# Start-up reordering: patch-row loads moved from the patch phase into the attention phase, first-group QKV blocks reordered with an earlier first score, weight preparation placed after the first patch normalisation

A Trainium2 kernel in raw Bass, reviewed for correctness before it was run.

## The reference

~~~python
import numpy as np
import jax
import jax.numpy as jnp
def _softmax(x, axis=-1):
    return jax.nn.softmax(x, axis=axis)
def _gelu(x):
    return jax.nn.gelu(x, approximate=True)
def _silu(x):
    return jax.nn.silu(x)
def _sigmoid(x):
    return jax.nn.sigmoid(x)
def _layernorm(x, axis=-1, eps=1e-05):
    m = jnp.mean(x, axis=axis, keepdims=True)
    v = jnp.var(x, axis=axis, keepdims=True)
    return (x - m) / jnp.sqrt(v + eps)
def _scatter_add(tgt, idx, src, axis=0):
    return tgt.at[idx].add(src)
def _segment_sum(src, seg, n):
    return jax.ops.segment_sum(src, seg, n)
kernel_name = 'mk_early_fusion_d1_tok_img1024_r4_8daf4b'
def setup_inputs(seed: int=0):
    np.random.seed(seed)
    _w = jnp.asarray
    def _rec_inputs():
        import jax
        import jax.numpy as jnp
        _rk = jax.random.key(seed)
        x = -0.00016672 + 0.999947 * jax.random.normal(jax.random.fold_in(_rk, 1), (32, 3, 96, 96), jnp.float32)
        txt = 0.00140885 + 1.4139 * jax.random.normal(jax.random.fold_in(_rk, 2), (32, 32, 256), jnp.float32)
        return (x, txt)
    x, txt = _rec_inputs()
    def _L0_tok_setup():
        import jax, jax.numpy as jnp
        import numpy as np
        B, C, H, W = (64, 3, 96, 96)
        P = 16
        NP = H // P * (W // P)
        PD = C * P * P
        ED = 256
        NCLS = 1
        def _layernorm(x, g, b, eps=1e-05):
            mu = jnp.mean(x, axis=-1, keepdims=True)
            var = jnp.mean(jnp.square(x - mu), axis=-1, keepdims=True)
            return (x - mu) * jax.lax.rsqrt(var + eps) * g + b
        key = jax.random.key(seed)
        ks = jax.random.split(key, 8)
        x = jax.random.normal(ks[0], (B, C, H, W), dtype=jnp.float32)
        ln1_g = jnp.ones((PD,), jnp.float32)
        ln1_b = jnp.zeros((PD,), jnp.float32)
        W_proj = jax.random.normal(ks[1], (PD, ED), jnp.float32) / np.sqrt(PD)
        b_proj = jnp.zeros((ED,), jnp.float32)
        ln2_g = jnp.ones((ED,), jnp.float32)
        ln2_b = jnp.zeros((ED,), jnp.float32)
        cls_token = jax.random.normal(ks[2], (1, NCLS, ED), jnp.float32)
        pos_emb = jax.random.normal(ks[3], (1, NP + NCLS, ED), jnp.float32)
        return {'x': x, 'ln1_g': ln1_g, 'ln1_b': ln1_b, 'W_proj': W_proj, 'b_proj': b_proj, 'ln2_g': ln2_g, 'ln2_b': ln2_b, 'cls_token': cls_token, 'pos_emb': pos_emb}
    _L0_tok_all = _L0_tok_setup()
    _L0_tok_in = {k: v for k, v in _L0_tok_all.items() if k in ('ln1_g', 'ln1_b', 'W_proj', 'b_proj', 'ln2_g', 'ln2_b', 'cls_token', 'pos_emb')}
    del _L0_tok_all
    def _L0_attn_setup():
        import jax, jax.numpy as jnp
        import numpy as np
        B, S, D = (2, 512, 256)
        H, P = (16, 64)
        NUM_OUT = 256
        key = jax.random.key(seed)
        ks = jax.random.split(key, 9)
        sc = 0.05
        return {'x': jax.random.normal(ks[0], (B, S, D), jnp.float32), 'q_w': jax.random.normal(ks[1], (H, P, D), jnp.float32) * sc, 'q_b': jax.random.normal(ks[2], (H, 1, P), jnp.float32) * sc, 'k_w': jax.random.normal(ks[3], (H, P, D), jnp.float32) * sc, 'k_b': jax.random.normal(ks[4], (H, 1, P), jnp.float32) * sc, 'v_w': jax.random.normal(ks[5], (H, P, D), jnp.float32) * sc, 'v_b': jax.random.normal(ks[6], (H, 1, P), jnp.float32) * sc, 'l_w': jax.random.normal(ks[7], (NUM_OUT, P * H), jnp.float32) * sc, 'l_b': jax.random.normal(ks[8], (1, NUM_OUT), jnp.float32) * sc}
    _L0_attn_all = _L0_attn_setup()
    _L0_attn_in = {k: v for k, v in _L0_attn_all.items() if k in ('q_w', 'q_b', 'k_w', 'k_b', 'v_w', 'v_b', 'l_w', 'l_b')}
    del _L0_attn_all
    def _L0_ffn_setup():
        import jax, jax.numpy as jnp
        import numpy as np
        import math
        N_EXP = 8
        TOP_K = 2
        CAPACITY_FACTOR = 1.25
        def _capacity(num_tokens):
            cap = math.floor(TOP_K * CAPACITY_FACTOR * num_tokens / N_EXP)
            cap += cap % 2
            return int(cap)
        key = jax.random.key(seed)
        k1, k2, k3, k4 = jax.random.split(key, 4)
        B, C, d = (4, 256, 256)
        x = jax.random.normal(k1, (B, C, d), dtype=jnp.float32)
        w_g = jax.random.normal(k2, (d, N_EXP), dtype=jnp.float32) * 0.02
        c_fc = jax.random.normal(k3, (N_EXP, d, 4 * d), dtype=jnp.float32) * 0.02
        c_proj = jax.random.normal(k4, (N_EXP, 4 * d, d), dtype=jnp.float32) * 0.02
        return {'x': x, 'w_g': w_g, 'c_fc': c_fc, 'c_proj': c_proj}
    _L0_ffn_all = _L0_ffn_setup()
    _L0_ffn_in = {k: v for k, v in _L0_ffn_all.items() if k in ('w_g', 'c_fc', 'c_proj')}
    del _L0_ffn_all
    return {'x': x, 'txt': txt, 'L0_tok_ln1_g': _L0_tok_in['ln1_g'], 'L0_tok_ln1_b': _L0_tok_in['ln1_b'], 'L0_tok_W_proj': _L0_tok_in['W_proj'], 'L0_tok_b_proj': _L0_tok_in['b_proj'], 'L0_tok_ln2_g': _L0_tok_in['ln2_g'], 'L0_tok_ln2_b': _L0_tok_in['ln2_b'], 'L0_tok_cls_token': _L0_tok_in['cls_token'], 'L0_tok_pos_emb': _L0_tok_in['pos_emb'], 'L0_attn_q_w': _L0_attn_in['q_w'], 'L0_attn_q_b': _L0_attn_in['q_b'], 'L0_attn_k_w': _L0_attn_in['k_w'], 'L0_attn_k_b': _L0_attn_in['k_b'], 'L0_attn_v_w': _L0_attn_in['v_w'], 'L0_attn_v_b': _L0_attn_in['v_b'], 'L0_attn_l_w': _L0_attn_in['l_w'], 'L0_attn_l_b': _L0_attn_in['l_b'], 'L0_ffn_w_g': _L0_ffn_in['w_g'], 'L0_ffn_c_fc': _L0_ffn_in['c_fc'], 'L0_ffn_c_proj': _L0_ffn_in['c_proj']}
def reference(x, txt, L0_tok_ln1_g, L0_tok_ln1_b, L0_tok_W_proj, L0_tok_b_proj, L0_tok_ln2_g, L0_tok_ln2_b, L0_tok_cls_token, L0_tok_pos_emb, L0_attn_q_w, L0_attn_q_b, L0_attn_k_w, L0_attn_k_b, L0_attn_v_w, L0_attn_v_b, L0_attn_l_w, L0_attn_l_b, L0_ffn_w_g, L0_ffn_c_fc, L0_ffn_c_proj):
    import jax
    import jax.numpy as jnp
    def _L0_tok_ref(x, ln1_g, ln1_b, W_proj, b_proj, ln2_g, ln2_b, cls_token, pos_emb):
        import jax, jax.numpy as jnp
        import numpy as np
        B, C, H, W = (64, 3, 96, 96)
        P = 16
        NP = H // P * (W // P)
        PD = C * P * P
        ED = 256
        NCLS = 1
        def _layernorm(x, g, b, eps=1e-05):
            mu = jnp.mean(x, axis=-1, keepdims=True)
            var = jnp.mean(jnp.square(x - mu), axis=-1, keepdims=True)
            return (x - mu) * jax.lax.rsqrt(var + eps) * g + b
        b = x.shape[0]
        h, w = (H // P, W // P)
        patches = x.reshape(b, C, h, P, w, P)
        patches = patches.transpose(0, 2, 4, 3, 5, 1).reshape(b, h * w, P * P * C)
        z = _layernorm(patches, ln1_g, ln1_b)
        z = jnp.einsum('bnp,pe->bne', z, W_proj) + b_proj
        z = _layernorm(z, ln2_g, ln2_b)
        cls = jnp.broadcast_to(cls_token, (b, NCLS, ED))
        z = jnp.concatenate([cls, z], axis=1)
        z = z + pos_emb
        return z
    def _L0_attn_ref(x, q_w, q_b, k_w, k_b, v_w, v_b, l_w, l_b):
        import jax, jax.numpy as jnp
        import numpy as np
        B, S, D = (2, 512, 256)
        H, P = (16, 64)
        NUM_OUT = 256
        q = jnp.einsum('bsd,hpd->bhsp', x, q_w) + q_b
        k = jnp.einsum('bsd,hpd->bhsp', x, k_w) + k_b
        v = jnp.einsum('bsd,hpd->bhsp', x, v_w) + v_b
        scores = jnp.einsum('bhqp,bhkp->bhqk', q, k) / jnp.sqrt(jnp.float32(P))
        attn = jax.nn.softmax(scores, axis=2)
        ctx = jnp.einsum('bhqk,bhkp->bqhp', attn, v)
        concat = ctx.reshape(ctx.shape[0], ctx.shape[1], H * P)
        out = concat @ l_w.T + l_b
        return out
    def _L0_ffn_ref(x, w_g, c_fc, c_proj):
        import jax, jax.numpy as jnp
        import numpy as np
        import math
        N_EXP = 8
        TOP_K = 2
        CAPACITY_FACTOR = 1.25
        def _capacity(num_tokens):
            cap = math.floor(TOP_K * CAPACITY_FACTOR * num_tokens / N_EXP)
            cap += cap % 2
            return int(cap)
        B, C, d = x.shape
        T = B * C
        cap = _capacity(T)
        xt = x.reshape(T, d)
        logits = xt @ w_g
        top_v, top_i = jax.lax.top_k(logits, TOP_K)
        full = jnp.full_like(logits, -jnp.inf)
        full = full.at[jnp.arange(T)[:, None], top_i].set(top_v)
        probs = jax.nn.softmax(full, axis=-1)
        exp_mask = jax.nn.one_hot(top_i, N_EXP, dtype=jnp.int32)
        exp_mask = jnp.transpose(exp_mask, (1, 0, 2))
        exp_rank = jnp.cumsum(exp_mask.reshape(TOP_K * T, N_EXP), axis=0) - 1
        exp_rank = exp_rank.reshape(TOP_K, T, N_EXP)
        exp_mask = exp_mask * (exp_rank < cap).astype(jnp.int32)
        exp_rank = jnp.sum(exp_mask * exp_rank, axis=-1)
        exp_weights = exp_mask.astype(x.dtype) * probs[None]
        rank_oh = jax.nn.one_hot(exp_rank, cap, dtype=x.dtype)
        cb_weight = jnp.einsum('kte,ktc->tec', exp_weights, rank_oh)
        sec_mask = (cb_weight != 0).astype(x.dtype)
        exp_batches = jnp.einsum('tec,td->ecd', sec_mask, xt)
        h = jax.nn.gelu(jnp.einsum('ecd,edf->ecf', exp_batches, c_fc), approximate=False)
        exp_out = jnp.einsum('ecf,efd->ecd', h, c_proj)
        out = cb_weight.reshape(T, N_EXP * cap) @ exp_out.reshape(N_EXP * cap, d)
        return out.reshape(B, C, d)
    h = _L0_tok_ref(x, L0_tok_ln1_g, L0_tok_ln1_b, L0_tok_W_proj, L0_tok_b_proj, L0_tok_ln2_g, L0_tok_ln2_b, L0_tok_cls_token, L0_tok_pos_emb)
    h = jnp.concatenate([h, txt], axis=1)
    h = h + _L0_attn_ref(_layernorm(h, axis=-1), L0_attn_q_w, L0_attn_q_b, L0_attn_k_w, L0_attn_k_b, L0_attn_v_w, L0_attn_v_b, L0_attn_l_w, L0_attn_l_b)
    h = h + _L0_ffn_ref(_layernorm(h, axis=-1), L0_ffn_w_g, L0_ffn_c_fc, L0_ffn_c_proj)
    return h
_drawn_inputs = setup_inputs
def setup_inputs(seed=0):
    import zlib
    import numpy as np
    out = dict(_drawn_inputs(seed))
    spreads = {'L0_tok_ln1_g': (1.0, 0.2),
     'L0_tok_ln1_b': (0.0, 0.1),
     'L0_tok_b_proj': (0.0, 0.1),
     'L0_tok_ln2_g': (1.0, 0.2),
     'L0_tok_ln2_b': (0.0, 0.1)}
    factors = {'L0_attn_q_b': 8.0, 'L0_attn_k_b': 7.643}
    for name, (base, spread) in spreads.items():
        noise = np.random.default_rng([zlib.crc32(name.encode()), seed]).standard_normal(out[name].shape)
        drawn = base * np.exp(spread * noise) if base else spread * noise
        out[name] = jnp.asarray(drawn.astype(out[name].dtype))
    for name, factor in factors.items():
        out[name] = (out[name] * factor).astype(out[name].dtype)
    return out
~~~

## The kernel before

This version passed the check below.

Parts that the change does not touch are left out, as marked.

~~~python
from contextlib import ExitStack
import concourse.bass as bass
from concourse import mybir
F32 = mybir.dt.float32
F32R = mybir.dt.float32r
BF16 = mybir.dt.bfloat16
I32 = mybir.dt.int32
U32 = mybir.dt.uint32
ALU = mybir.AluOpType
ACT = mybir.ActivationFunctionType
AX = mybir.AxisListType.X
BATCH, SEQ, D = 32, 69, 256
NPATCH, NTXT, PD = 36, 32, 768
HEADS, HD = 16, 64
NEXP, FF, TOPK = 8, 1024, 2
TOKENS = BATCH * SEQ
CAP = TOPK * 5 * TOKENS // (4 * NEXP)
CAP += CAP % 2
EPS = 1e-5
SCALE = HD ** -0.5
KD = D // 128
KP = PD // 128
KF = FF // 128
PAIRS = HEADS // 2
PT = BATCH * NPATCH // 128
PIECES = range(2, 8)
PIECE = 3 * HEADS * HD // len(PIECES)
BPG = 4
GROUPS = BATCH // BPG
GT = BPG * SEQ
TPG = 3
TR = GT // TPG
TILES = GROUPS * TPG
NQKV = 3 * PAIRS
UNITS = 2 * BPG
UH = HEADS // 2
UP = UH // 2
ROW = D + 1 + NEXP
NSLOT = NEXP * CAP
XR = CAP // 6
XT = CAP // XR
HALVES = ((0, CAP // 2 + CAP // 2 % 2), (CAP // 2 + CAP // 2 % 2, CAP))
ROUTED = 28
FAR = 1 << 20
def runs(first, count):
    found = []
    for b in range(BPG):
# ... lines 48 to 54 left out
POS_RUNS = runs(0, 1 + NPATCH)
PATCH_RUNS = runs(1, NPATCH)
TEXT_RUNS = runs(1 + NPATCH, NTXT)
class Step:
    def __init__(self, i, k=None, span=1):
        self.i, self.k, self.span = i, k, span
    def of(self, f):
        if self.k is None:
            return f(self.i)
        return self.k * (f(self.i + self.span) - f(self.i)) + f(self.i)
def sweep(eng, body, n, head, tail, span):
    for i in range(head):
        body(Step(i))
    with eng.Fori(0, (n - head - tail) // span) as k:
        for i in range(head, head + span):
            body(Step(i, k, span))
    for i in range(n - tail, n):
        body(Step(i))
def wait(eng, sem, step, f):
    assert step.k is None or f(step.i) >= 0
    if step.k is not None or f(step.i) > 0:
        eng.wait_ge(sem, step.of(f))
def wait_apart(eng, sem, step, f):
    wait(eng, sem, step, f)
    if step.k is not None:
        eng.nop(nofuse=True)
def bank_uses():
    order = [("xt", 0, c) for c in range(KD)] + [("qkv", 0, c) for c in range(NQKV)]
    for g in range(GROUPS + 1):
        for u in range(UNITS):
            order += group_uses(g, u)
    return {use: (n % 2, n // 2 + 1) for n, use in enumerate(order)}
def qkv_of(u):
    first = (0, 0, 5, 8, 12, 15, 19, 22, NQKV)
    return range(first[u], first[u + 1])
def group_uses(g, u):
    uses = []
    if g >= 1:
        uses += {0: [("proj", g - 1, c) for c in range(KD)],
                 2: [("ytr", g - 1, 0), ("ytr", g - 1, 1)],
# ... lines 95 to 101 left out
def program(nc, patches, txt, ln1_g, ln1_b, w_proj, b_proj, ln2_g, ln2_b, cls, pos,
            w_qkv, b_qkv, w_l, b_l, w_g, c_fc, c_proj, ident_in, out):
    USE = bank_uses()
    z_dram = nc.dram_tensor("patch_rows", (PT * 128, D), F32, kind="Internal").ap()
    slots_dram = nc.dram_tensor("slot_rows", (NSLOT, ROW), F32, kind="Internal").ap()
    ctx = ExitStack()
    with ctx:
        def sb(name, shape, dt=F32, stack=ctx):
            return stack.enter_context(nc.sbuf_tensor(name, shape, dt))
        def sem(name):
            return ctx.enter_context(nc.semaphore(name))
        pair = [ctx.enter_context(nc.psum_tensor(f"pair{i}", [128, 2, 512], F32)) for i in range(2)]
        shared = [ctx.enter_context(nc.psum_tensor(f"shared{i}", [128, 512], F32)) for i in range(2)]
        vt_ps = ctx.enter_context(nc.psum_tensor("vt_ps", [128, 512], F32))
        ct_ps = ctx.enter_context(nc.psum_tensor("ct_ps", [128, 512], F32))
# ... lines 117 to 243 left out
            sem(n) for n in ("s_xe", "s_xe_hi", "s_xe_lo", "s_mid", "s_gelu", "s_act_hi", "s_act_lo", "s_y", "s_yrow", "s_added"))
        def use(kind, step, shift, c):
            bank = USE[(kind, step.i + shift, c)][0]
            return bank, lambda i: USE[(kind, i + shift, c)][1]
        def f32(ap):
            return ap.bitcast(F32)
        def piece(st):
            c = st.of(lambda i: (i - 2) * PIECE)
            return slice(c, c + PIECE) if st.k is None else bass.ds(c, PIECE)
        block = ctx.enter_context(nc.Block())
        @block.sync
        def _(sp):
            sp.dma_start(wp_raw, w_proj.rearrange("(k p) n -> p k n", p=128)).then_inc(s_wp, 16)
            sp.dma_start(patch[0], patches[0]).then_inc(s_patch[0], 16)
            sp.dma_start(ident[:, :], ident_in).then_inc(s_ident, 16)
            sp.dma_start(g1_sb[:, :], ln1_g).then_inc(s_small, 16)
            sp.dma_start(b1_sb[:, :], ln1_b).then_inc(s_small, 16)
            sp.dma_start(g2_sb[:, :], ln2_g.broadcast_to([128, D])).then_inc(s_small, 16)
            sp.dma_start(b2_sb[:, :], ln2_b.broadcast_to([128, D])).then_inc(s_small, 16)
            sp.dma_start(zb_sb[:, :], b_proj.broadcast_to([128, D])).then_inc(s_small, 16)
            sp.dma_start(patch[1], patches[1]).then_inc(s_patch[1], 16)
            sp.dma_start(bq_sb[:, :], b_qkv).then_inc(s_const, 16)
            sp.dma_start(bl_sb[:, :], b_l).then_inc(s_const, 16)
            sp.dma_start(wg_sb[:, :, :], w_g.rearrange("(k p) n -> p k n", p=128)).then_inc(s_const, 16)
            every = rows[:, :, 0:D].rearrange("p (g t) d -> p t g d", t=TPG)
            txt_seq = txt.rearrange("(g b) s d -> b s g d", b=BPG)
            for b in range(BPG):
                t, r = divmod(b * SEQ, TR)
                sp.dma_start(every[r:r + 1, t, :, :], cls.unsqueeze(1).broadcast_to([1, GROUPS, D])).then_inc(s_rest_rows, 16)
            for b, n, r, t, m in TEXT_RUNS:
                sp.dma_start(every[r:r + m, t, :, :], txt_seq[b, n:n + m, :, :]).then_inc(s_rest_rows, 16)
            sp.dma_start(wl_raw, w_l.rearrange("(k p) n -> p k n", p=128)).then_inc(s_wll, 16)
            sp.wait_ge(s_pool, 1)
            for _, n, r, t, m in POS_RUNS:
                sp.dma_start(pos_sb[r:r + m, t, :], pos[n:n + m, :]).then_inc(s_pos, 16)
            def load_rows(st, shift):
                g = st.of(lambda i: i + shift)
                for n in range(2):
                    wait_apart(sp, s_zdma[(st.i + shift + n) % 2], st, lambda i: 16 * ((i + shift + n) // 2 + 1))
                wait_apart(sp, s_rows[(st.i + shift) % 2], st, lambda i: 16 * len(PATCH_RUNS) * ((i + shift) // 2))
                for b, n, r, t, m in PATCH_RUNS:
                    sp.dma_start(rows[r:r + m, bass.ds(g * TPG + t, 1), 0:D],
                                 z_dram[bass.ds((g * BPG + b) * NPATCH + n, m), :].rearrange("(m o) d -> m o d", o=1))\
                      .then_inc(s_rows[(st.i + shift) % 2], 16)
            def stage_a(st):
                if st.i in PIECES:
                    w = piece(st)
                    sp.dma_start(wq_raw[:, :, w], w_qkv.rearrange("(k p) n -> p k n", p=128)[:, :, w])\
                      .then_inc(s_wql[st.i % 2], 16)
                if st.i + 2 < PT:
                    wait_apart(sp, s_pT, st, lambda i: i + 1)
                    j = st.of(lambda i: i + 2)
                    sp.dma_start(patch[st.i % 2], patches[bass.ds(j, 1), :, :].rearrange("o p n -> (o p) n"))\
                      .then_inc(s_patch[st.i % 2], 16)
                if st.i >= 2:
                    j = st.of(lambda i: i - 2)
                    wait_apart(sp, s_zrow, st, lambda i: i - 1)
                    sp.dma_start(z_dram[bass.ds(j * 128, 128), :], z_row[st.i % 2][:, :]).then_inc(s_zdma[st.i % 2], 16)
                if st.i >= 3:
                    load_rows(st, -3)
            sweep(sp, stage_a, PT + 2, 3, 4, 2)
            out_tile = out.rearrange("(t p) d -> p t d", p=TR)
            with sp.Fori(0, GROUPS) as g:
                sp.wait_ge(s_h2, g + 1)
                sp.dma_start(out_tile[:, bass.ds(g * TPG, TPG), :], h2[:, :, :]).then_inc(s_h2_out, 16)
            def load_fc(e):
                sp.dma_start(raw_fc[:, :, :], c_fc[e].rearrange("o (k p) n -> p (o k) n", p=128)).then_inc(s_fcl, 16)
            def load_pj(e):
                sp.dma_start(raw_pj[:, :, :], c_proj[e].rearrange("o (k p) n -> p (o k) n", p=128)).then_inc(s_pjl, 16)
            def load_slots(e, p):
                sp.dma_start(xg[p][:, :, :],
                             slots_dram[bass.ds(e * CAP, CAP), :].rearrange("(t p) n -> p t n", p=XR))\
                  .then_inc(s_xg[p], 16)
            bank, n = USE[("logit", GROUPS - 1, 0)]
            sp.wait_ge(s_full[bank], n)
            sp.wait_ge(s_c_lo, UNITS * GROUPS)
            sp.wait_ge(s_free[0], USE[("logit", GROUPS - 1, 0)][1] - 1)
            load_fc(slice(0, 1))
            load_pj(slice(0, 1))
# ... lines 323 to 334 left out
            sweep(sp, stage_d, NEXP, 1, 1, 2)
            sp.wait_ge(s_h2_out, 16 * GROUPS)
            sp.wait_ge(s_added, 16 * XT * NEXP)
        @block.gpsimd
        def _(pool):
# ... lines 340 to 353 left out
            pool.iota(base[:, :, :], pattern=[[CAP, NEXP], [0, TOPK * TILES]], base=FAR, channel_multiplier=0,
                      allow_small_or_imprecise_dtypes=True).then_inc(s_masks, 1)
            def root(rs, st, ready, f, done):
                wait(pool, ready, st, f)
                pool.tensor_tensor(rs, rs, half[0:rs.shape[0], 0:rs.shape[1]], ALU.pow).then_inc(done, 1)
            def add_positions(st, shift):
                g = st.of(lambda i: i + shift)
                wait(pool, s_rows[(st.i + shift) % 2], st, lambda i: 16 * len(PATCH_RUNS) * ((i + shift) // 2 + 1))
                r = rows[:, g * TPG:(g + 1) * TPG, 0:D] if st.k is None else rows[:, bass.ds(g * TPG, TPG), 0:D]
                pool.tensor_tensor(r, r, pos_sb[:, :, :], ALU.add).then_inc(s_h, 1)
            def stage_a(st):
                if st.i + 1 < PT:
                    root(a_rs[:, :], st, s_a_ln, lambda i: 3 * (i + 2), s_a_rs)
                if st.i >= 2:
                    p = st.i % 2
                    wait(pool, s_zn, st, lambda i: i - 1)
                    pool.tensor_tensor(z_row[p][:, :], z_row[p][:, :], g2_sb[:, :], ALU.mult).then_inc(s_zmul, 1)
                    wait(pool, s_zmul, st, lambda i: i - 1)
                    pool.tensor_tensor(z_row[p][:, :], z_row[p][:, :], b2_sb[:, :], ALU.add).then_inc(s_zrow, 1)
                if 1 <= st.i <= PT:
                    root(z_rs[:, :], st, s_z_ln, lambda i: 3 * i, s_z_rs)
                if st.i in PIECES:
                    w = piece(st)
                    wait(pool, s_wq_hi, st, lambda i: i - 1)
                    pool.tensor_tensor(wq_lo[:, 0, w], wq_raw[:, 0, w], f32(wq_hi[:, 0, w]), ALU.subtract)\
                        .then_inc(s_wq_lo, 1)
                if st.i == PT - 1:
                    pool.wait_ge(s_pos, 16 * len(POS_RUNS))
                    pool.wait_ge(s_rest_rows, 16 * (BPG + len(TEXT_RUNS)))
                    add_positions(Step(0), 0)
            pool.wait_ge(s_half, 1)
            root(a_rs[:, :], Step(0), s_a_ln, lambda i: 3, s_a_rs)
            pool.wait_ge(s_small, 80)
            sweep(pool, stage_a, PT + 2, 3, 4, 2)
            def fill_slots(st):
# ... lines 389 to 395 left out
            def root_mid(st, shift):
# ... lines 397 to 400 left out
                pool.tensor_copy(dst, xn[:, :, :]).then_inc(s_x2c, 1)
            def stage_b(st):
                if st.i + 1 < GROUPS:
                    root_in(st, 1)
# ... lines 405 to 416 left out
            pool.wait_ge(s_fill, 16 * NEXP)
            pool.wait_ge(s_x2c, GROUPS)
            pool.wait_ge(s_route, ROUTED)
            for n in range(TOPK * TILES):
# ... lines 421 to 423 left out
            def stage_d(st):
                p = st.i % 2
                wait(pool, s_added, st, lambda i: 16 * XT * i)
                if st.i == 0:
                    pool.wait_ge(s_h2_out, 16 * GROUPS)
                for t in range(XT):
                    wait_apart(pool, s_yrow, st, lambda i: XT * i + t + 1)
# ... lines 431 to 435 left out
        def _(act):
            act.wait_ge(s_wp_s, KP)
            act.activation(wp_hi, wp_g[:, :, :], ACT.Copy).then_inc(s_wp_hi, 1)
            def stage_a(st):
                if st.i < PT:
# ... lines 441 to 461 left out
            def put_xT(st, shift):
                for c in range(KD):
                    bank, nth = use("xt", st, shift, c)
                    wait(act, s_full[bank], st, nth)
                    act.activation(xT_hi[:, c, :], shared[bank][:, 0:GT], ACT.Copy).then_inc(s_xT_hi, 1)
            def put_exp(st, u):
                n = lambda i: UNITS * i + u + 1
                wait(act, s_sub, st, lambda i: n(i) + 1)
                e = expo[(u + 1) % 2][:, :, :]
                act.activation(e, e, ACT.Exp, scale=SCALE).then_inc(s_exp, 1)
            def put_ctx(st, u):
                wait(act, s_ctx, st, lambda i: UNITS * i + u + 1)
                act.activation(ctx_hi[:, UP * (u % 2):UP * (u % 2 + 1), SEQ * (u // 2):SEQ * (u // 2 + 1)],
                               ct_ps[:, 0:UP * SEQ].rearrange("p (k n) -> p k n", k=UP), ACT.Copy)\
# ... lines 476 to 478 left out
                    bank, nth = use("proj", st, shift, c)
                    wait(act, s_full[bank], st, nth)
                    act.activation(yT[:, c, :], shared[bank][:, 0:GT], ACT.Identity,
                                   bias=bl_sb[:, c:c + 1]).then_inc(s_free[bank], 1)
            def put_x2T(st, shift):
                for c in range(KD):
                    bank, nth = use("x2t", st, shift, c)
                    wait(act, s_full[bank], st, nth)
                    act.activation(x2T[:, c, :], shared[bank][:, 0:GT], ACT.Copy).then_inc(s_free[bank], 1)
            act.wait_ge(s_const, 48)
            act.wait_ge(s_wl_lo, 2)
            put_xT(Step(0), 0)
            for c in range(NQKV):
                put_qkv(Step(0), 0, c)
            put_exp(Step(-1), UNITS - 1)
            def stage_b(st):
                more, before = st.i + 1 < GROUPS, st.i >= 1
                for u in range(UNITS):
                    blocks = list(qkv_of(u)) if more else []
                    if u == 4 and before:
                        put_x2T(st, -1)
                    for c in blocks[:-1][:2]:
                        put_qkv(st, 1, c)
                    if u == 0 and before:
                        put_y(st, -1)
                    if more or u + 1 < UNITS:
                        put_exp(st, u)
# ... lines 506 to 541 left out
                    for h, (a, b) in enumerate(HALVES):
                        gelu = act.activation(act_f[f % 2][:, a:b], pair[f % 2][:, h, 0:b - a], ACT.Gelu)
                    gelu.then_inc(s_gelu, 1)
                    if f < 4:
                        split_pj(st, f)
                if st.i + 1 < NEXP:
                    for q in range(4):
                        split_fc(st, 1, q)
                    put_xe(st, 1)
            sweep(act, stage_d, NEXP, 1, 1, 2)
        @block.vector
        def _(dve):
            dve.wait_ge(s_wp, 16)
            dve.wait_ge(s_small, 80)
            for k in range(KP):
                dve.tensor_scalar(wp_g[:, k, :], wp_raw[:, k, :], g1_sb[:, k:k + 1], None, ALU.mult).then_inc(s_wp_s, 1)
            dve.tensor_copy(b1_wide, b1_sb[:, :].unsqueeze(2).broadcast_to([128, KP, 128])).then_inc(s_b1w, 1)
            dve.wait_ge(s_wp_hi, 1)
            dve.tensor_tensor(wp_lo, wp_g[:, :, :], f32(wp_hi), ALU.subtract).then_inc(s_wp_lo, 1)
            def norm_patches(st, shift):
                p = (st.i + shift) % 2
                wait(dve, s_patch[p], st, lambda i: 16 * ((i + shift) // 2 + 1))
                x = patch[p]
                for h in range(2):
                    stats = dve.bn_stats(a_stat[:, h, :], x[:, h * 384:(h + 1) * 384])
                stats.then_inc(s_a_ln, 1)
                wait_apart(dve, s_a_ln, st, lambda i: 3 * (i + shift) + 1)
                dve.bn_aggr(a_mv[:, :], a_stat[:, :, :].rearrange("p a b -> p (a b)")).then_inc(s_a_ln, 1)
                wait(dve, s_a_ln, st, lambda i: 3 * (i + shift) + 2)
                dve.tensor_scalar(a_rs[:, :], a_mv[:, 1:2], EPS, None, ALU.add).then_inc(s_a_ln, 1)
            def norm_patches_end(st, shift):
                p = (st.i + shift) % 2
                x = patch[p]
                wait(dve, s_a_rs, st, lambda i: i + shift + 1)
                dve.tensor_scalar(x, x, a_mv[:, 0:1], a_rs[:, 0:1], ALU.subtract, ALU.mult).then_inc(s_pn, 1)
            def low_patches(st):
                p = st.i % 2
                for h in range(2):
                    wait(dve, s_pT_hi, st, lambda i: 2 * i + h + 1)
                    dve.tensor_tensor(pT_lo[p][:, 3 * h:3 * h + 3, :],
                                      pair[p][:, h, 0:384].rearrange("p (k n) -> p k n", k=3),
                                      f32(pT_hi[p][:, 3 * h:3 * h + 3, :]), ALU.subtract).then_inc(s_pT_lo, 1)
            def norm_z(st):
                p = (st.i - 1) % 2
# ... lines 586 to 593 left out
                wait(dve, s_z_ln, st, lambda i: 3 * (i - 1) + 2)
                dve.tensor_scalar(z_rs[:, :], z_mv[:, 1:2], EPS, None, ALU.add).then_inc(s_z_ln, 1)
            def norm_z_end(st):
                z = z_row[st.i % 2][:, :]
                wait(dve, s_z_rs, st, lambda i: i - 1)
                dve.tensor_scalar(z, z, z_mv[:, 0:1], z_rs[:, 0:1], ALU.subtract, ALU.mult).then_inc(s_zn, 1)
            def rows_of(st, shift):
                g = st.of(lambda i: i + shift)
# ... lines 602 to 604 left out
            def norm_in(st, shift):
                src = rows_of(st, shift)
                wait(dve, s_h, st, lambda i: i + shift + 1)
                for t in range(TPG):
                    stats = dve.bn_stats(n_stat[:, t, :], src[t])
                stats.then_inc(s_n_ln, 1)
                wait_apart(dve, s_n_ln, st, lambda i: 3 * (i + shift) + 1)
                for t in range(TPG):
                    stats = dve.bn_aggr(n_mv[:, t, :], n_stat[:, t, :])
                stats.then_inc(s_n_ln, 1)
                wait(dve, s_n_ln, st, lambda i: 3 * (i + shift) + 2)
                dve.tensor_scalar(n_rs[:, :], n_mv[:, :, 1], EPS, None, ALU.add).then_inc(s_n_ln, 1)
            norm_patches(Step(0), 0)
            norm_patches_end(Step(0), 0)
            dve.wait_ge(s_bw, 1)
            dve.tensor_tensor(zb_sb[:, :], zb_sb[:, :], vt_ps[:, 0:D], ALU.add).then_inc(s_zb, 1)
            dve.wait_ge(s_zb, 1)
            def stage_a(st):
                if st.i + 1 < PT:
                    norm_patches(st, 1)
                if st.i >= 2:
                    norm_z_end(st)
                if st.i < PT:
                    low_patches(st)
                if st.i + 1 < PT:
                    norm_patches_end(st, 1)
                if 1 <= st.i <= PT:
                    norm_z(st)
                if st.i in PIECES:
                    w = piece(st)
                    wait(dve, s_wq_hi, st, lambda i: i - 1)
                    dve.tensor_tensor(wq_lo[:, 1, w], wq_raw[:, 1, w], f32(wq_hi[:, 1, w]), ALU.subtract)\
                        .then_inc(s_wq_lo2, 1)
                if st.i in (PT - 1, PT):
                    dve.wait_ge(s_wl_hi, st.i - PT + 2)
                    w = slice((st.i - PT + 1) * 4, (st.i - PT + 2) * 4)
                    dve.tensor_tensor(wl_lo[:, w, :], wl_raw[:, w, :], f32(wl_hi[:, w, :]), ALU.subtract)\
# ... lines 642 to 645 left out
            def norm_in_end(st, shift):
                src = rows_of(st, shift)
                wait(dve, s_n_rs, st, lambda i: i + shift + 1)
                for t in range(TPG):
                    done = dve.tensor_scalar(xn[:, t, :], src[t], n_mv[:, t, 0:1], n_rs[:, t:t + 1],
                                             ALU.subtract, ALU.mult)
                done.then_inc(s_xn, 1)
            def low_xT(st, shift):
                for c in range(KD):
                    bank, nth = use("xt", st, shift, c)
                    wait(dve, s_xT_hi, st, lambda i: KD * (i + shift) + c + 1)
                    dve.tensor_tensor(xT_lo[:, c, :], shared[bank][:, 0:GT], f32(xT_hi[:, c, :]), ALU.subtract)\
                        .then_inc(s_xT_lo, 1)
                    dve.wait_ge(s_xT_lo, st.of(lambda i: KD * (i + shift) + c + 1))
                    dve.sem_inc(s_free[bank], 1)
            def take_max(st, u):
                sc = pair[u % 2][0:SEQ, :, 0:UP * SEQ].rearrange("s e (q k) -> s e q k", k=SEQ)
                tp = top[:, :].rearrange("s (e q) -> s e q", e=2)
                ex = expo[u % 2][:, :, :].rearrange("s (e q) k -> s e q k", e=2)
                wait(dve, s_score, st, lambda i: UNITS * i + u + 1)
                dve.tensor_reduce(tp, sc, AX, ALU.max).then_inc(s_top, 1)
                wait(dve, s_top, st, lambda i: UNITS * i + u + 1)
                wait(dve, s_ctx, st, lambda i: UNITS * i + u - 1)
                dve.tensor_tensor(ex, sc, tp.unsqueeze(3).broadcast_to([SEQ, 2, UP, SEQ]), ALU.subtract)\
                    .then_inc(s_sub, 1)
            def weigh_values(st, u):
                wait(dve, s_exp, st, lambda i: UNITS * i + u + 1)
                dve.tensor_reduce(zsum[:, :], expo[u % 2][:, :, :], AX, ALU.add).then_inc(s_zs, 1)
                wait(dve, s_zs, st, lambda i: UNITS * i + u + 1)
                dve.reciprocal(zinv[:, :], zsum[:, :]).then_inc(s_zi, 1)
                wait(dve, s_zi, st, lambda i: UNITS * i + u + 1)
                wait(dve, s_vt, st, lambda i: UNITS * i + u + 1)
                wait(dve, s_ctx, st, lambda i: UNITS * i + u - 1)
                zi = zinv[:, :].rearrange("s (e q) -> s q e", e=2).unsqueeze(3).broadcast_to([SEQ, UP, 2, HD])
                dve.tensor_tensor(vals[u % 2][:, :, :].rearrange("s (q e) d -> s q e d", e=2),
                                  vt_ps[0:SEQ, :].rearrange("s (q e d) -> s q e d", e=2, d=HD), zi, ALU.mult)\
                    .then_inc(s_val, 1)
            def low_ctx(st, u):
                at = (slice(None), slice(UP * (u % 2), UP * (u % 2 + 1)), slice(SEQ * (u // 2), SEQ * (u // 2 + 1)))
                wait(dve, s_c_hi, st, lambda i: UNITS * i + u + 1)
                dve.tensor_tensor(ctx_lo[at], ct_ps[:, 0:UP * SEQ].rearrange("p (k n) -> p k n", k=UP),
                                  f32(ctx_hi[at]), ALU.subtract).then_inc(s_c_lo, 1)
            def residual(st, shift):
                g = st.of(lambda i: i + shift)
# ... lines 690 to 696 left out
            def norm_mid(st, shift):
# ... lines 698 to 708 left out
                wait(dve, s_m_ln, st, lambda i: 3 * (i + shift) + 2)
                dve.tensor_scalar(m_rs[:, :], m_mv[:, :, 1], EPS, None, ALU.add).then_inc(s_m_ln, 1)
            def norm_mid_end(st, shift):
                wait(dve, s_m_rs, st, lambda i: i + shift + 1)
                for t in range(TPG):
                    done = dve.tensor_scalar(xn[:, t, :], h2[:, t, :], m_mv[:, t, 0:1], m_rs[:, t:t + 1],
                                             ALU.subtract, ALU.mult)
                done.then_inc(s_x2, 1)
            def put_logits(st, shift):
                g = st.of(lambda i: i + shift)
# ... lines 719 to 807 left out
            def low_fc(st, shift, q):
                wait(dve, s_fc_hi, st, lambda i: 4 * (i + shift) + q + 1)
                w = slice(q * FF // 4, (q + 1) * FF // 4)
                dve.tensor_tensor(fc_lo[:, :, w], raw_fc[:, :, w], f32(fc_hi[:, :, w]), ALU.subtract).then_inc(s_fc_lo, 1)
            def low_pj(st, q):
                wait(dve, s_pj_hi, st, lambda i: 4 * i + q + 1)
                w = slice(q * KF // 4, (q + 1) * KF // 4)
                dve.tensor_tensor(pj_lo[:, w, :], raw_pj[:, w, :], f32(pj_hi[:, w, :]), ALU.subtract).then_inc(s_pj_lo, 1)
            def low_xe(st, shift):
                for n in range(2 * KD):
# ... lines 818 to 825 left out
            def stage_d(st):
                p = st.i % 2
                col = D + 1 + st.of(lambda i: i)
                def put_y(t):
                    wait(dve, s_y, st, lambda i: XT * i + t + 1)
                    w = xg[p][:, t, col:col + 1] if st.k is None else xg[p][:, t, bass.ds(col, 1)]
                    dve.tensor_scalar(yrow[p][:, t, :], shared[t % 2][0:XR, 0:D], w, None, ALU.mult).then_inc(s_yrow, 1)
                for f in range(KF):
                    wait(dve, s_gelu, st, lambda i: KF * i + f + 1)
# ... lines 835 to 853 left out
                if st.k is not None:
                    dve.nop(nofuse=True)
            sweep(dve, stage_d, NEXP, 1, 1, 2)
        @block.tensor
        def _(pe):
            def three(dst, terms, n_max=None):
                last = len(terms) - 1
                for n, (l_hi, l_lo, r_hi, r_lo) in enumerate(terms):
                    pe.matmul(dst, l_hi, r_hi, start=(n == 0), stop=False)
                    pe.matmul(dst, l_hi, r_lo, start=False, stop=False)
                    done = pe.matmul(dst, l_lo, r_hi, start=False, stop=(n == last))
                return done
            pe.wait_ge(s_b1w, 1)
            for k in range(KP):
                done = pe.matmul(vt_ps[:, 0:D], b1_wide[:, k, :], wp_raw[:, k, :], start=(k == 0), stop=(k == KP - 1))
            done.then_inc(s_bw, 1)
            def turn_patches(st, shift):
                p = (st.i + shift) % 2
                wait(pe, s_pn, st, lambda i: i + shift + 1)
                wait(pe, s_pT_lo, st, lambda i: 2 * (i + shift - 1))
                for k in range(KP):
                    done = pe.transpose(pair[p][:, k // 3, k % 3 * 128:(k % 3 + 1) * 128],
                                        patch[p][:, k * 128:(k + 1) * 128], ident[:, :])
                done.then_inc(s_pT, 1)
            def project(st):
                p = st.i % 2
                wait(pe, s_pT_lo, st, lambda i: 2 * (i + 1))
                wait(pe, s_z1, st, lambda i: i - 1)
                three(shared[p][:, 0:D], [(pT_hi[p][:, k, :], pT_lo[p][:, k, :], wp_hi[:, k, :], wp_lo[:, k, :])
                                          for k in range(KP)]).then_inc(s_z, 1)
            pe.wait_ge(s_ident, 16)
            turn_patches(Step(0), 0)
            pe.wait_ge(s_wp_lo, 1)
            def stage_a(st):
                if st.i + 1 < PT:
                    turn_patches(st, 1)
                if st.i < PT:
                    project(st)
            sweep(pe, stage_a, PT + 2, 3, 4, 2)
            def free(st, kind, shift, c):
                bank, nth = use(kind, st, shift, c)
                wait(pe, s_free[bank], st, lambda i: nth(i) - 1)
                return bank
            def taken(st, kind, shift, blocks):
                for bank in range(2):
# ... lines 899 to 904 left out
            def turn_x(st, shift):
                wait(pe, s_xn, st, lambda i: i + shift + 1)
                for c in range(KD):
                    bank = free(st, "xt", shift, c)
                    for t in range(TPG):
                        done = pe.transpose(shared[bank][:, t * TR:(t + 1) * TR], xn[:, t, c * 128:(c + 1) * 128],
                                            ident[0:TR, 0:TR])
                    done.then_inc(s_full[bank], 1)
            def project_qkv(st, shift, c):
                if c == 0:
# ... lines 915 to 919 left out
            def turn_values(st, u):
                b, h = u // 2, u % 2
                blocks = range(2 * PAIRS + UP * h, 2 * PAIRS + UP * (h + 1))
                taken(st, "qkv", 0, blocks)
                wait(pe, s_val, st, lambda i: UNITS * i + u)
                for q, c in enumerate(blocks):
                    done = pe.transpose(vt_ps[0:SEQ, q * 128:(q + 1) * 128],
                                        qkv[st.i % 2][:, c, b * SEQ:(b + 1) * SEQ], ident[:, :])
                done.then_inc(s_vt, 1)
            def score(st, u):
                b, h = u // 2, u % 2
                s = slice(b * SEQ, (b + 1) * SEQ)
                taken(st, "qkv", 0, range(2 * UP * h, 2 * UP * (h + 1)))
                wait(pe, s_sub, st, lambda i: UNITS * i + u - 1)
                for q in range(UP):
                    for e in range(2):
                        c, r = 2 * (UP * h + q), slice(HD * e, HD * (e + 1))
                        done = pe.matmul(pair[u % 2][0:SEQ, e, q * SEQ:(q + 1) * SEQ], qkv[st.i % 2][r, c + 1, s],
                                         qkv[st.i % 2][r, c, s], start=True, stop=True)
                done.then_inc(s_score, 1)
            def context(st, u):
                wait(pe, s_exp, st, lambda i: UNITS * i + u + 1)
                wait(pe, s_val, st, lambda i: UNITS * i + u + 1)
                wait(pe, s_c_lo, st, lambda i: UNITS * i + u)
                for q in range(UP):
                    for e in range(2):
                        done = pe.matmul(ct_ps[HD * e:HD * (e + 1), q * SEQ:(q + 1) * SEQ], vals[u % 2][:, 2 * q + e, :],
                                         expo[u % 2][:, UP * e + q, :], start=True, stop=True)
                done.then_inc(s_ctx, 1)
            def project_out(st, shift):
                wait(pe, s_c_lo, st, lambda i: UNITS * (i + shift + 1))
                for c in range(KD):
                    bank = free(st, "proj", shift, c)
# ... lines 953 to 955 left out
            def turn_y(st, shift):
                ready(st, "proj", "ytr", shift)
                for n, tiles in enumerate((range(2), range(2, TPG))):
                    bank = free(st, "ytr", shift, n)
                    for t in tiles:
                        for c in range(KD):
                            at = (t - tiles[0]) * D + c * 128
                            done = pe.transpose(shared[bank][0:TR, at:at + 128], yT[:, c, t * TR:(t + 1) * TR], ident[:, :])
                    done.then_inc(s_full[bank], 1)
            def turn_x2(st, shift):
                wait(pe, s_x2, st, lambda i: i + shift + 1)
                for c in range(KD):
                    bank = free(st, "x2t", shift, c)
                    for t in range(TPG):
                        done = pe.transpose(shared[bank][:, t * TR:(t + 1) * TR], xn[:, t, c * 128:(c + 1) * 128],
                                            ident[0:TR, 0:TR])
                    done.then_inc(s_full[bank], 1)
            def logit(st, shift):
                ready(st, "x2t", "logit", shift)
                bank = free(st, "logit", shift, 0)
                for t in range(TPG):
                    for c in range(KD):
                        done = pe.matmul(shared[bank][0:TR, t * NEXP:(t + 1) * NEXP], x2T[:, c, t * TR:(t + 1) * TR],
                                         wg_sb[:, c, :], start=(c == 0), stop=(c == KD - 1))
                done.then_inc(s_full[bank], 1)
            pe.wait_ge(s_z1, PT)
            pe.wait_ge(s_zb, 1)
            turn_x(Step(0), 0)
            for c in range(NQKV):
                if c % 4 == 0:
                    pe.wait_ge(s_wq_lo, c // 4 + 1)
                    pe.wait_ge(s_wq_lo2, c // 4 + 1)
                project_qkv(Step(0), 0, c)
            pe.wait_ge(s_const, 48)
            pe.wait_ge(s_wl_lo, 2)
            score(Step(0), 0)
            def stage_b(st):
                more, before = st.i + 1 < GROUPS, st.i >= 1
                for u in range(UNITS):
                    turn_values(st, u)
                    if u + 1 < UNITS:
                        score(st, u + 1)
                    elif more:
                        score(Step(st.i + 1, st.k, st.span), 0)
                    if u == 0 and before:
                        project_out(st, -1)
                    if u == 0 and more:
                        turn_x(st, 1)
# ... lines 1004 to 1027 left out
            def turn_slots(st, shift):
                p = (st.i + shift) % 2
                wait(pe, s_xg[p], st, lambda i: 16 * ((i + shift) // 2 + 1))
                for n in range(2 * KD):
                    c, h = n // 2, n % 2
                    wait(pe, s_xe_lo, st, lambda i: 2 * KD * (i + shift) + n - 1)
                    for t in range(3):
                        done = pe.transpose((vt_ps, ct_ps)[h][:, t * XR:(t + 1) * XR],
                                            xg[p][:, 3 * h + t, c * 128:(c + 1) * 128], ident[0:XR, 0:XR])
                    done.then_inc(s_xe, 1)
            pe.wait_ge(s_route, ROUTED)
            turn_slots(Step(0), 0)
            def stage_d(st):
                wait(pe, s_xe_lo, st, lambda i: 2 * KD * (i + 1))
                wait(pe, s_fc_lo, st, lambda i: 4 * (i + 1))
                for f in range(KF):
                    wait(pe, s_gelu, st, lambda i: KF * i + f - 1)
                    w = slice(f * 128, (f + 1) * 128)
                    for h, (a, b) in enumerate(HALVES):
                        done = three(pair[f % 2][:, h, 0:b - a],
                                     [(fc_hi[:, k, w], fc_lo[:, k, w], xe_hi[:, k, a:b], xe_lo[:, k, a:b]) for k in range(KD)])
                    done.then_inc(s_mid, 1)
                wait(pe, s_pj_lo, st, lambda i: 4 * (i + 1))
                for t in range(XT):
# ... lines 1052 to 1061 left out
def kernel(x, txt, L0_tok_ln1_g, L0_tok_ln1_b, L0_tok_W_proj, L0_tok_b_proj, L0_tok_ln2_g, L0_tok_ln2_b,
# ... lines 1063 to 1086 left out
    for name, a in inputs.items():
        arrays[name] = np.ascontiguousarray(a)
        args[name] = nc.dram_tensor(name, arrays[name].shape, mybir.dt.from_np(arrays[name].dtype), kind="ExternalInput").ap()
    out = nc.dram_tensor("out", (TOKENS, D), F32, kind="ExternalOutput").ap()
# ... lines 1091 to 1094 left out
~~~

## The change

The change shortens the start of the kernel. The first patch tile is loaded, normalised and transposed before the projection weights are prepared. Only the first three groups' rows are fetched back from `z_dram` during the patch phase, and the other five are fetched three groups ahead inside the output loop of the attention phase. The first group's QKV blocks are projected in a new order (`START`), and the first score and its exponential are moved into the projection loops so that they run before all 24 blocks are done.

~~~diff
--- before.py
+++ after.py
@@ -31,8 +31,9 @@
 TPG = 3
 TR = GT // TPG
 TILES = GROUPS * TPG
 NQKV = 3 * PAIRS
+START = [*range(8), *range(16, 20), *range(8, 16), *range(20, NQKV)]
 UNITS = 2 * BPG
 UH = HEADS // 2
 UP = UH // 2
 ROW = D + 1 + NEXP
@@ -78,9 +79,9 @@
     wait(eng, sem, step, f)
     if step.k is not None:
         eng.nop(nofuse=True)
 def bank_uses():
-    order = [("xt", 0, c) for c in range(KD)] + [("qkv", 0, c) for c in range(NQKV)]
+    order = [("xt", 0, c) for c in range(KD)] + [("qkv", 0, c) for c in START]
     for g in range(GROUPS + 1):
         for u in range(UNITS):
             order += group_uses(g, u)
     return {use: (n % 2, n // 2 + 1) for n, use in enumerate(order)}
@@ -252,10 +253,10 @@
             return slice(c, c + PIECE) if st.k is None else bass.ds(c, PIECE)
         block = ctx.enter_context(nc.Block())
         @block.sync
         def _(sp):
+            sp.dma_start(patch[0], patches[0]).then_inc(s_patch[0], 16)
             sp.dma_start(wp_raw, w_proj.rearrange("(k p) n -> p k n", p=128)).then_inc(s_wp, 16)
-            sp.dma_start(patch[0], patches[0]).then_inc(s_patch[0], 16)
             sp.dma_start(ident[:, :], ident_in).then_inc(s_ident, 16)
             sp.dma_start(g1_sb[:, :], ln1_g).then_inc(s_small, 16)
             sp.dma_start(b1_sb[:, :], ln1_b).then_inc(s_small, 16)
             sp.dma_start(g2_sb[:, :], ln2_g.broadcast_to([128, D])).then_inc(s_small, 16)
@@ -279,9 +280,10 @@
             def load_rows(st, shift):
                 g = st.of(lambda i: i + shift)
                 for n in range(2):
                     wait_apart(sp, s_zdma[(st.i + shift + n) % 2], st, lambda i: 16 * ((i + shift + n) // 2 + 1))
-                wait_apart(sp, s_rows[(st.i + shift) % 2], st, lambda i: 16 * len(PATCH_RUNS) * ((i + shift) // 2))
+                if st.i + shift >= 2:
+                    wait_apart(sp, s_rows[(st.i + shift) % 2], st, lambda i: 16 * len(PATCH_RUNS) * ((i + shift) // 2))
                 for b, n, r, t, m in PATCH_RUNS:
                     sp.dma_start(rows[r:r + m, bass.ds(g * TPG + t, 1), 0:D],
                                  z_dram[bass.ds((g * BPG + b) * NPATCH + n, m), :].rearrange("(m o) d -> m o d", o=1))\
                       .then_inc(s_rows[(st.i + shift) % 2], 16)
@@ -298,15 +300,19 @@
                 if st.i >= 2:
                     j = st.of(lambda i: i - 2)
                     wait_apart(sp, s_zrow, st, lambda i: i - 1)
                     sp.dma_start(z_dram[bass.ds(j * 128, 128), :], z_row[st.i % 2][:, :]).then_inc(s_zdma[st.i % 2], 16)
-                if st.i >= 3:
-                    load_rows(st, -3)
+                if PT - 3 <= st.i < PT:
+                    load_rows(Step(st.i), 3 - PT)
             sweep(sp, stage_a, PT + 2, 3, 4, 2)
             out_tile = out.rearrange("(t p) d -> p t d", p=TR)
-            with sp.Fori(0, GROUPS) as g:
-                sp.wait_ge(s_h2, g + 1)
+            def stage_b(st):
+                if st.i + 3 < GROUPS:
+                    load_rows(st, 3)
+                g = st.of(lambda i: i)
+                wait_apart(sp, s_h2, st, lambda i: i + 1)
                 sp.dma_start(out_tile[:, bass.ds(g * TPG, TPG), :], h2[:, :, :]).then_inc(s_h2_out, 16)
+            sweep(sp, stage_b, GROUPS, 0, 4, 2)
             def load_fc(e):
                 sp.dma_start(raw_fc[:, :, :], c_fc[e].rearrange("o (k p) n -> p (o k) n", p=128)).then_inc(s_fcl, 16)
             def load_pj(e):
                 sp.dma_start(raw_pj[:, :, :], c_proj[e].rearrange("o (k p) n -> p (o k) n", p=128)).then_inc(s_pjl, 16)
@@ -487,11 +493,12 @@
                     act.activation(x2T[:, c, :], shared[bank][:, 0:GT], ACT.Copy).then_inc(s_free[bank], 1)
             act.wait_ge(s_const, 48)
             act.wait_ge(s_wl_lo, 2)
             put_xT(Step(0), 0)
-            for c in range(NQKV):
+            for n, c in enumerate(START):
                 put_qkv(Step(0), 0, c)
-            put_exp(Step(-1), UNITS - 1)
+                if n == 11:
+                    put_exp(Step(-1), UNITS - 1)
             def stage_b(st):
                 more, before = st.i + 1 < GROUPS, st.i >= 1
                 for u in range(UNITS):
                     blocks = list(qkv_of(u)) if more else []
@@ -550,15 +557,8 @@
                     put_xe(st, 1)
             sweep(act, stage_d, NEXP, 1, 1, 2)
         @block.vector
         def _(dve):
-            dve.wait_ge(s_wp, 16)
-            dve.wait_ge(s_small, 80)
-            for k in range(KP):
-                dve.tensor_scalar(wp_g[:, k, :], wp_raw[:, k, :], g1_sb[:, k:k + 1], None, ALU.mult).then_inc(s_wp_s, 1)
-            dve.tensor_copy(b1_wide, b1_sb[:, :].unsqueeze(2).broadcast_to([128, KP, 128])).then_inc(s_b1w, 1)
-            dve.wait_ge(s_wp_hi, 1)
-            dve.tensor_tensor(wp_lo, wp_g[:, :, :], f32(wp_hi), ALU.subtract).then_inc(s_wp_lo, 1)
             def norm_patches(st, shift):
                 p = (st.i + shift) % 2
                 wait(dve, s_patch[p], st, lambda i: 16 * ((i + shift) // 2 + 1))
                 x = patch[p]
@@ -615,8 +615,15 @@
                 wait(dve, s_n_ln, st, lambda i: 3 * (i + shift) + 2)
                 dve.tensor_scalar(n_rs[:, :], n_mv[:, :, 1], EPS, None, ALU.add).then_inc(s_n_ln, 1)
             norm_patches(Step(0), 0)
             norm_patches_end(Step(0), 0)
+            dve.wait_ge(s_wp, 16)
+            dve.wait_ge(s_small, 80)
+            for k in range(KP):
+                dve.tensor_scalar(wp_g[:, k, :], wp_raw[:, k, :], g1_sb[:, k:k + 1], None, ALU.mult).then_inc(s_wp_s, 1)
+            dve.tensor_copy(b1_wide, b1_sb[:, :].unsqueeze(2).broadcast_to([128, KP, 128])).then_inc(s_b1w, 1)
+            dve.wait_ge(s_wp_hi, 1)
+            dve.tensor_tensor(wp_lo, wp_g[:, :, :], f32(wp_hi), ALU.subtract).then_inc(s_wp_lo, 1)
             dve.wait_ge(s_bw, 1)
             dve.tensor_tensor(zb_sb[:, :], zb_sb[:, :], vt_ps[:, 0:D], ALU.add).then_inc(s_zb, 1)
             dve.wait_ge(s_zb, 1)
             def stage_a(st):
@@ -862,12 +869,8 @@
                     pe.matmul(dst, l_hi, r_hi, start=(n == 0), stop=False)
                     pe.matmul(dst, l_hi, r_lo, start=False, stop=False)
                     done = pe.matmul(dst, l_lo, r_hi, start=False, stop=(n == last))
                 return done
-            pe.wait_ge(s_b1w, 1)
-            for k in range(KP):
-                done = pe.matmul(vt_ps[:, 0:D], b1_wide[:, k, :], wp_raw[:, k, :], start=(k == 0), stop=(k == KP - 1))
-            done.then_inc(s_bw, 1)
             def turn_patches(st, shift):
                 p = (st.i + shift) % 2
                 wait(pe, s_pn, st, lambda i: i + shift + 1)
                 wait(pe, s_pT_lo, st, lambda i: 2 * (i + shift - 1))
@@ -882,8 +885,12 @@
                 three(shared[p][:, 0:D], [(pT_hi[p][:, k, :], pT_lo[p][:, k, :], wp_hi[:, k, :], wp_lo[:, k, :])
                                           for k in range(KP)]).then_inc(s_z, 1)
             pe.wait_ge(s_ident, 16)
             turn_patches(Step(0), 0)
+            pe.wait_ge(s_b1w, 1)
+            for k in range(KP):
+                done = pe.matmul(vt_ps[:, 0:D], b1_wide[:, k, :], wp_raw[:, k, :], start=(k == 0), stop=(k == KP - 1))
+            done.then_inc(s_bw, 1)
             pe.wait_ge(s_wp_lo, 1)
             def stage_a(st):
                 if st.i + 1 < PT:
                     turn_patches(st, 1)
@@ -980,16 +987,16 @@
                 done.then_inc(s_full[bank], 1)
             pe.wait_ge(s_z1, PT)
             pe.wait_ge(s_zb, 1)
             turn_x(Step(0), 0)
-            for c in range(NQKV):
-                if c % 4 == 0:
-                    pe.wait_ge(s_wq_lo, c // 4 + 1)
-                    pe.wait_ge(s_wq_lo2, c // 4 + 1)
+            pe.wait_ge(s_wq_lo, len(PIECES))
+            pe.wait_ge(s_wq_lo2, len(PIECES))
+            for n, c in enumerate(START):
                 project_qkv(Step(0), 0, c)
+                if n == 9:
+                    score(Step(0), 0)
             pe.wait_ge(s_const, 48)
             pe.wait_ge(s_wl_lo, 2)
-            score(Step(0), 0)
             def stage_b(st):
                 more, before = st.i + 1 < GROUPS, st.i >= 1
                 for u in range(UNITS):
                     turn_values(st, u)
~~~

## The check

The check is the build for the chip, then a run in the instruction-level simulator with its race detector on. The run must end, and the outputs must be finite and agree with the reference within bounds. The ways it can end:

A. it passes
B. a data race: two accesses to the same memory (SBUF, PSUM or DRAM) that nothing orders, a PSUM bank conflict among them
C. a semaphore race: a wait that different increments can meet, or an increment or clear that is not ordered with a wait and can change what the wait sees
D. deadlock or hang: instructions wait on each other for ever, whether the build finds the cycle, the simulator stops, or the run times out
E. NaN or inf turns up in an output or on the way
F. wrong values: finite, but they differ from the reference by more than the check allows
G. a read of memory that was never written or still holds another tile's data, or an access out of bounds
H. the build refuses the kernel: no space, an operand or instruction that the hardware rules do not allow, or a check of the builder such as low-precision accumulation
I. the chip stops the program with an error

## The review, before the run

Constants: PT = 32·36/128 = 9, GROUPS = 8, NQKV = 24, PIECES = 2..7.

**Row loads on the sync queue (least trusted).** Groups 0, 1 and 2 should be loaded under `if PT - 3 <= st.i < PT: load_rows(Step(st.i), 3 - PT)`, that is at st.i = 6, 7 and 8. The driver is `sweep(sp, stage_a, PT + 2, 3, 4, 2)` with n = 11.
- The head emits st.i = 0, 1, 2.
- The `Fori` runs (11−3−4)//2 = 2 trips, and its body is built only for st.i = 3 and 4. Stages 5 and 6 exist only as trip k = 1 of those two bodies.
- The tail is `range(7, 11)`.

The Python value st.i = 6 therefore never occurs. The condition is false for 3 and 4, so the loop body contains no load. Stage 7 loads group 1, stage 8 loads group 2, and `stage_b` loads `st.i + 3`, which is groups 3..7. No shown code loads group 0. The old test `st.i >= 3` held for the loop body and used `st.of`, so it covered every stage.

**Consequence in semaphore counts.** Let L = len(PATCH_RUNS). At stage 8, SP stores tile 6 and then enters `load_rows(Step(8), -6)` for group 2. There st.i + shift = 2, so it waits for `s_rows[0]` ≥ 16·L·(2//2) = 16·L. Only even groups increment `s_rows[0]`. Group 0 was skipped, group 2 sits behind this wait, and groups 4 and 6 come later on the same queue. The count stays at 0 and SP stops.

GpSimd at st.i = PT − 1 runs `add_positions(Step(0), 0)`, which waits for the same 16·L and stops too. DVE's `norm_in` for group 0 waits on `s_h`, and PE's `turn_x` waits on `s_xn`. Nothing outside this set can raise `s_rows[0]`. The wait precedes any read of the missing rows, so this is a hang and not an uninitialised read.

**z_dram ordering.** At stages 7 and 8 the `s_zdma` thresholds (16/32 and 32/32) lie below what has been issued. A later store of the same parity needs `z_row` to be reused, which should follow the earlier store's completion; the guard inside `norm_z` is not shown. On that basis the waits are sound.

**stage_b on SP.** `sweep(sp, stage_b, GROUPS, 0, 4, 2)` has loop bodies 0 and 1 for two trips, then tail 4..7. Groups 3..6 and then 7 are loaded, and eight output stores are issued. The `s_rows` thresholds are linear with span 2. This part is right.

**START and banks.** The order is a permutation of 24. Blocks 16–19 move to positions 8–11 and 8–15 to positions 12–19, so parity and bank are unchanged and only the use numbers move. `bank_uses`, PE and ACT all follow `START`. `taken` is called on 0–7, 8–15, 16–19 and 20–23, each still ascending. Only group 0 changes, through constant steps at the start.

**Early score and exp.** PE scores after position 9 and needs blocks 0–7 freed, which ACT does without waiting on the score. ACT's `put_exp` after position 11 needs `s_sub` ≥ 1 from DVE, which needs that score. No cycle is visible. The `s_wl_lo` wait that PE now makes later is still implied through ACT's own wait before `put_xT`. `pair[0]` is free because `project` waited for `s_pT_lo` = 18.

**wq waits.** PE waits for 6 on both counters. GpSimd and DVE each increment once for every stage in 2..7, so 6 is reached in the patch phase.

**Weight preparation move.** DVE finishes patch 0 using GpSimd's `root`, then produces `s_wp_s`, `s_b1w` and `s_wp_lo`. PE transposes patch 0 first and then computes `s_bw`. ACT's `s_wp_s` wait is met later. There is no cycle. The swapped DMAs have separate semaphores.

**Numerics, shapes, space.** The arithmetic and allocations are unchanged.

Chances: A 3%, B 2%, C 2%, D 90%, E 0.5%, F 0.5%, G 1%, H 0.5%, I 0.5%.

Forecast: D

## The result

The version deadlocked.

~~~text
DeadlockException: Deadlock detected!
simulate(): machine quiescent with 51 timeline(s) still parked — deadlock:
  core 0 I-1148: parked on SemWait { wait: SyncWait { sync_type: semaphore, id: 144, ant_name: Some("s_full0"), wait_mode: sem_ge_imm, wait_value: Some(1), wait_reg: None }, receive_overhead_ns: 8 }
  core 0 I-1150: parked on DeviceAcquire { device: Engine { engine: Activation, component: WAIT_STAGE }, role: OTHER, parts: DeviceParts { mask: 65535, mode: 0 } }
  core 0 I-1152: parked on DeviceAcquire { device: Engine { engine: Activation, component: WAIT_STAGE }, role: OTHER, parts: DeviceParts { mask: 65535, mode: 0 } }
  core 0 I-1154: parked on DeviceAcquire { device: Engine { engine: Activation, component: WAIT_STAGE }, role: OTHER, parts: DeviceParts { mask: 65535, mode: 0 } }
  core 0 I-1156: parked on DeviceAcquire { device: Engine { engine: Activation, component: WAIT_STAGE }, role: OTHER, parts: DeviceParts { mask: 65535, mode: 0 } }
  core 0 I-1158: parked on DeviceAcquire { device: Engine { engine: Activation, component: WAIT_STAGE }, role: OTHER, parts: DeviceParts { mask: 65535, mode: 0 } }
  core 0 I-1160: parked on DeviceAcquire { device: Engine { engine: Activation, component: WAIT_STAGE }, role: OTHER, parts: DeviceParts { mask: 65535, mode: 0 } }
  core 0 I-1162: parked on DeviceAcquire { device: Engine { engine: Activation, component: WAIT_STAGE }, role: OTHER, parts: DeviceParts { mask: 65535, mode: 0 } }
  core 0 I-1164: parked on DeviceAcquire { device: Engine { engine: Activation, component: WAIT_STAGE }, role: OTHER, parts: DeviceParts { mask: 65535, mode: 0 } }
  core 0 I-1172: parked on DeviceAcquire { device: Engine { engine: Activation, component: ISSUE_QUEUE }, role: OTHER, parts: DeviceParts { mask: 65535, mode: 0 } }
  core 0 I-173: parked on SemWait { wait: SyncWait { sync_type: semaphore, id: 121, ant_name: Some("s_rows0"), wait_mode: sem_ge_imm, wait_value: Some(80), wait_reg: None }, receive_overhead_ns: 0 }
  core 0 I-2221: parked on SemWait { wait: SyncWait { sync_type: semaphore, id: 148, ant_name: Some("s_h"), wait_mode: sem_ge_imm, wait_value: Some(1), wait_reg: None }, receive_overhead_ns: 7 }
  core 0 I-2222: parked on DeviceAcquire { device: Engine { engine: DVE, component: WAIT_STAGE }, role: OTHER, parts: DeviceParts { mask: 65535, mode: 0 } }
  core 0 I-2223: parked on DeviceAcquire { device: Engine { engine: DVE, component: WAIT_STAGE }, role: OTHER, parts: DeviceParts { mask: 65535, mode: 0 } }
  core 0 I-
~~~

## The repair

A later version passed the same check. Against the failing version:

~~~diff
--- before.py
+++ after.py
@@ -295,20 +295,20 @@
                 if st.i + 2 < PT:
                     wait_apart(sp, s_pT, st, lambda i: i + 1)
                     j = st.of(lambda i: i + 2)
                     sp.dma_start(patch[st.i % 2], patches[bass.ds(j, 1), :, :].rearrange("o p n -> (o p) n"))\
                       .then_inc(s_patch[st.i % 2], 16)
                 if st.i >= 2:
                     j = st.of(lambda i: i - 2)
                     wait_apart(sp, s_zrow, st, lambda i: i - 1)
                     sp.dma_start(z_dram[bass.ds(j * 128, 128), :], z_row[st.i % 2][:, :]).then_inc(s_zdma[st.i % 2], 16)
-                if PT - 3 <= st.i < PT:
-                    load_rows(Step(st.i), 3 - PT)
+                if PT - 2 <= st.i <= PT:
+                    load_rows(Step(st.i), 2 - PT)
             sweep(sp, stage_a, PT + 2, 3, 4, 2)
             out_tile = out.rearrange("(t p) d -> p t d", p=TR)
             def stage_b(st):
                 if st.i + 3 < GROUPS:
                     load_rows(st, 3)
                 g = st.of(lambda i: i)
                 wait_apart(sp, s_h2, st, lambda i: i + 1)
                 sp.dma_start(out_tile[:, bass.ds(g * TPG, TPG), :], h2[:, :, :]).then_inc(s_h2_out, 16)
             sweep(sp, stage_b, GROUPS, 0, 4, 2)
~~~

## Why

**The fault.** The loads of groups 0, 1 and 2 are emitted under `if PT - 3 <= st.i < PT:` with `load_rows(Step(st.i), 3 - PT)`. With PT = 9 that means st.i = 6, 7 and 8.

The driver is `sweep(sp, stage_a, PT + 2, 3, 4, 2)`, n = 11.
- The head calls the body with st.i = 0, 1, 2.
- The `Fori` makes (11 − 3 − 4)//2 = 2 trips. Its body is built once, with st.i = 3 and 4; on the chip these stand for stages 3, 4 and then 5, 6.
- The tail calls the body with 7 to 10.

No Python call ever has st.i = 6. The test is a Python `if`, decided when the program is built, so it is false for 3 and 4 and the loop body holds no load. Stage 7 loads group 1, stage 8 loads group 2, and `stage_b` loads groups 3 to 7. Group 0 has no load.

The old `if st.i >= 3: load_rows(st, -3)` held for 3 and 4 and passed `st` on, so it covered the loop's stages too.

**The count.** A group of 276 rows is cut into tiles of 92. Its four patch spans start at rows 1, 70, 139 and 208, and each is 36 long. Only the second crosses a tile edge, so there are five patch runs and 16·5 = 80 per group. This is the `wait_value: Some(80)` on `s_rows0`.

**Order on the sync queue.** The load of group 0 should stand before stage 8 and is absent. Next comes stage 8's wait for `s_rows[0]` ≥ 80, from 16·5·(2//2). Behind that wait stand group 2's own DMAs, then groups 4 and 6 in `stage_b`. These are the only remaining increments of the even semaphore in the code shown. SP therefore waits for increments that are either missing or behind its own wait.

**The other engines.** GpSimd's `add_positions(Step(0), 0)` at st.i = PT − 1 wants the same 80. Its `tensor_tensor` is what would raise `s_h`. The `s_h` ≥ 1 wait in the message matches `norm_in` for group 0 on DVE. ACT's `s_full0` ≥ 1 matches the first wait in `put_xT`, for a transpose of `xn` that PE makes only after `s_xn`.

**The repair.** `if PT - 2 <= st.i <= PT:` with `load_rows(Step(st.i), 2 - PT)` picks st.i = 7, 8, 9, all in the tail. The groups are 0, 1, 2. Group 0's five DMAs at stage 7 raise `s_rows[0]` to 80, which meets GpSimd's wait and group 2's wait at stage 9; they stand ahead of the latter on SP's queue and need nothing that GpSimd does after its wait. Stage 9's store needs `s_zrow` ≥ 8, which GpSimd gives after adding group 0's positions; that load is already earlier on the SP queue. Both changed lines belong together: the condition chooses emitted stages and the shift renumbers the groups. This is a cure, since it supplies the missing load.

`START`, the early score, the moved weight preparation, the swapped DMAs, the guard `if st.i + shift >= 2:` and `stage_b` are unchanged in the passing version, so they did not cause the deadlock.

**Not settled.** The printed list is cut off. It does not say whether I-173 belongs to SP or GpSimd, since both waits have the value 80. The place where `norm_in` is called for group 0 is left out.

## On a chip

It would hang on a chip as well, because no instruction in the code shown raises `s_rows[0]` to 80 ahead of the waits; this rests on the code, and no chip run is shown. The Trainium skill, on its page "Debugging Trainium Hangs", lists an unsatisfiable set of semaphore waits as a cause of kernel hangs, which end in an execution timeout.

## The review in hindsight

The review named the cause and the letter. The deciding step was to list the Python values that `sweep` passes to the body and not the stages it stands for: "The Python value st.i = 6 therefore never occurs." It then followed the parity of `s_rows` and found that the next even-group increments all stand behind SP's own wait. That separated a hang from a read of unwritten rows, because every shown consumer of group 0 is behind a wait that cannot be met.

The message agrees with its chain: `s_rows0` at one group's worth, `s_h` at 1, and ACT waiting on PE's first transpose of `xn`. The review left L symbolic. Working it out from the tile geometry would have given the 80 in advance, but the argument did not need it. It also found no fault in the other changed areas, in one case by assuming a guard that is not shown, and the passing version keeps all of them as they were.

## What to carry to other kernels

When a loop body is built once for several runtime trips, a host-side `if` on the step number sees only the values used at build time. After changing such a condition or moving work to other stages, list the values the driver really passes (head, the body's first trip, tail) and check that every group is covered exactly once, counting a loop body once per trip. Then follow each semaphore that the skipped or moved work raises, by parity if there are two, and check that none of the increments a wait needs is missing or stands behind that wait on the same queue.
